# A change to a kernel

A Trainium2 kernel in Tile for eight cores. Each change is traced through the code before it is run; then its result is given, and at the end why.

## The inputs

From the reference program:

~~~python
kernel_name = 'mk_conv_preact_d1_conv_nchw256_r2_d849b3'
_drawn_inputs = setup_float32
def setup_float32(seed: int=0):
    np.random.seed(seed)
    _w = jnp.asarray
    def _rec_inputs():
        import jax
        import jax.numpy as jnp
        _gk = jax.random.key(0)
        x = -0.0002091 + 1 * jax.random.normal(jax.random.fold_in(_gk, 1), (32, 128, 56, 56), jnp.float32)
        return x
    x = _rec_inputs()
    def _L0_conv_setup():
        import jax, jax.numpy as jnp
        import numpy as np
        THRESHOLD = 0.05
        def _quantize(weight, Wp, Wn):
            max_val = jnp.max(jnp.abs(weight))
            safe_max = jnp.where(max_val > 0, max_val, jnp.ones_like(max_val))
            w_norm = jnp.where(max_val > 0, weight / safe_max, weight)
            delta = THRESHOLD * jnp.max(jnp.abs(w_norm))
            tern = jnp.where(w_norm > delta, 1.0, jnp.where(w_norm < -delta, -1.0, 0.0)).astype(weight.dtype)
            wq = jnp.where(tern > 0, Wp[0] * tern, jnp.where(tern < 0, Wn[0] * tern, tern))
            return wq
        key = jax.random.key(0)
        k1, k2, k3 = jax.random.split(key, 3)
        x = jax.random.normal(k1, (32, 128, 56, 56), dtype=jnp.float32)
        weight = jax.random.normal(k2, (128, 128, 3, 3), dtype=jnp.float32) * 0.05
        bias = jax.random.normal(k3, (128,), dtype=jnp.float32) * 0.01
        Wp = jnp.ones((1,), dtype=jnp.float32)
        Wn = jnp.ones((1,), dtype=jnp.float32)
        return {'x': x, 'weight': weight, 'bias': bias, 'Wp': Wp, 'Wn': Wn}
    _L0_conv_all = _L0_conv_setup()
    _L0_conv_in = {k: v for k, v in _L0_conv_all.items() if k in ('weight', 'bias', 'Wp', 'Wn')}
    del _L0_conv_all
    return {'x': x, 'L0_conv_weight': _L0_conv_in['weight'], 'L0_conv_bias': _L0_conv_in['bias'], 'L0_conv_Wp': _L0_conv_in['Wp'], 'L0_conv_Wn': _L0_conv_in['Wn']}
def setup_float32(seed=0):
    import zlib
    import numpy as np
    out = dict(_drawn_inputs(seed))
    spreads = {}
    factors = {'L0_conv_bias': 174.019}
    for name, (base, spread) in spreads.items():
        noise = np.random.default_rng([zlib.crc32(name.encode()), seed]).standard_normal(out[name].shape)
        drawn = base * np.exp(spread * noise) if base else spread * noise
        out[name] = jnp.asarray(drawn.astype(out[name].dtype))
    for name, factor in factors.items():
        out[name] = (out[name] * factor).astype(out[name].dtype)
    return out
def setup_inputs():
    return {k: jnp.asarray(v).astype(jnp.bfloat16) for k, v in setup_float32(0).items()}
~~~

## The kernel

This version passes the check below.

~~~python
import math
import numpy as np
import concourse.bass as bass
from concourse import mybir
from concourse.masks import make_identity
from concourse.libnrt import ArmIdentity, get_fabric
BF = mybir.dt.bfloat16
F32 = mybir.dt.float32
ACT = mybir.ActivationFunctionType
ALU = mybir.AluOpType
AX = mybir.AxisListType
ET = mybir.EngineType
N_CORES = 8
NS = 4
H = 56
HW = H * H
CH = 8 * H
NCH = HW // CH
PW = H + 2
EPS = 1e-5
THR = float(np.float32(0.05))
WH = 128 * 9 // 2
SW = 64
UNITS = [[(0, 5), (5, 5), (10, 6), (16, 6), (22, 6), (28, 7), (35, 7), (42, 7), (49, 7)]] + [[(8 * i, 8) for i in range(7)]] * 3
ROUNDS = [(0, r, n, 2 if r < 28 else 1) for r, n in UNITS[0]]
ROUNDS += [(1, r, n, 1) for r, n in UNITS[1]]
ROUNDS += [(2, r, n, 1) for r, n in ((0, 8), (8, 16), (24, 16), (40, 16))]
ROUNDS += [(3, r, n, 1) for r, n in ((0, 16), (16, 16), (32, 24))]
SLOT = [0, 1, 2, 0]
PART = [0, 0, 1, 1]
DUMMY_A, DUMMY_C = 20, 14
def input_shard_spec():
    return {"x": (("core_a", "core_b", "hbm"), None, None, None)}
_BY_LOGICAL = {}
def _chip(arm):
    if not _BY_LOGICAL:
        for k in range(128):
            a = ArmIdentity(k, n=128)
            _BY_LOGICAL[a.logical] = a.pa
    base = arm.logical - arm.logical % N_CORES
    return [_BY_LOGICAL[base + r] for r in range(N_CORES)]
def kernel(tc, ins, outs):
    nc = tc.nc
    x, w, bias = ins["x"], ins["L0_conv_weight"], ins["L0_conv_bias"]
    wp, wn = ins["L0_conv_Wp"], ins["L0_conv_Wn"]
    xv = x.rearrange("n c h w -> n c (h w)")
    ov = outs[0].rearrange("(r n) c h w -> n c r (h w)", n=NS)
    fabric = get_fabric()
    with tc.sbuf_pool(name="const", bufs=1) as cp, \
         tc.sbuf_pool(name="work", bufs=2) as wk, \
         tc.psum_pool(name="ps", bufs=5) as pp, \
         tc.psum_pool(name="ps1", bufs=1) as pt:
        xr = cp.tile([128, NS, HW], BF, name="xr")
        recv = cp.tile([128, 3, 7, HW], BF, name="recv")
        wraw = cp.tile([128, 128 * 9 + 2], BF, name="wraw")
        wq = cp.tile([128, 9, 128], BF, name="wq")
        wT = cp.tile([128, 9, 128], BF, name="wT")
        wb = cp.tile([128, 9, 128], BF, name="wb")
        wa = cp.tile([128, 9, 128], BF, name="wa")
        ident = cp.tile([128, 128], BF, name="ident")
        gm = cp.tile([128, 128], F32, name="gm")
        gmq = cp.tile([128, 128], F32, name="gmq")
        gmb = cp.tile([128, 128], BF, name="gmb")
        gmqb = cp.tile([128, 128], BF, name="gmqb")
        gsel = cp.tile([128, 32], F32, name="gsel")
        diag = cp.tile([128, 128], BF, name="diag")
        onesb = cp.tile([128, 128], BF, name="onesb")
        biasb = cp.tile([128, 1], BF, name="biasb")
        wpn = cp.tile([128, 2], BF, name="wpn")
        wpnf = cp.tile([128, 2], F32, name="wpnf")
        biasf = cp.tile([128, 1], F32, name="biasf")
        epst = cp.tile([128, 1], F32, name="epst")
        thr2 = cp.tile([128, 2], F32, name="thr2")
        junk = cp.tile([128, 7, CH], BF, name="junk")
        junkv = cp.tile([128, CH], BF, name="junkv")
        sq3 = cp.tile([128, CH], BF, name="sq3")
        sq6 = cp.tile([128, CH], BF, name="sq6")
        mx = cp.tile([128, 1], F32, name="mx")
        nm = cp.tile([128, 1], F32, name="nm")
        ex2 = cp.tile([128, 1], F32, name="ex2")
        mall = cp.tile([128, 1], F32, name="mall")
        dpn = cp.tile([128, 2], F32, name="dpn")
        asum = cp.tile([128, 6], F32, name="asum")
        xns = [cp.tile([128, PW * PW], BF, name=f"xn{i}") for i in range(2)]
        tpa = pt.tile([128, 3, 128], BF, name="tpa")
        tpb = pt.tile([128, 6, 128], BF, name="tpb")
        sm = pt.tile([128, 512], F32, name="sm")
        warm = pp.tile([128, 8, H], F32, name="cps")[:].rearrange("p a b -> p (a b)")[:, 0:128]
        xs, xq = (pp.tile([128, 8, H], F32, name="cps")[:].rearrange("p a b -> p (a b)")[:, 0:SW] for _ in range(2))
        def stats_chunk(st, j, i, c):
            nc.vector.bn_stats(out=st[:, i, :], in_=xr[:, j, c * CH:(c + 1) * CH])
        def chunk0(c):
            return xr[:, 0, c * CH:(c + 1) * CH]
        def square_act(c, o, hi=CH):
            nc.scalar.activation(out=junk[:, o, :hi], in_=chunk0(c)[:, :hi], func=ACT.Square, accum_out=asum[:, o:o + 1])
        def square_dve(c, o, lo):
            nc.vector.scalar_tensor_tensor(out=junkv[:, lo:], in0=chunk0(c)[:, lo:], scalar=1.0, in1=chunk0(c)[:, lo:],
                                           op0=ALU.mult, op1=ALU.mult, accum_out=asum[:, o:o + 1])
        def sum_pe(to, src, lhsT, lo=0, hi=CH // SW, first=False, last=False):
            for i in range(lo, hi):
                nc.tensor.matmul(to, lhsT=lhsT[:], rhs=src[:, i * SW:(i + 1) * SW], start=first and i == 0,
                                 stop=last and i == CH // SW - 1)
        def moments(mv, st, n):
            nc.vector.bn_aggr(out=mv, in_=st[:, :n, :].rearrange("p a b -> p (a b)"))
            nc.vector.scalar_tensor_tensor(out=mv[:, 1:2], in0=mv[:, 0:1], scalar=mv[:, 0:1], in1=mv[:, 1:2],
                                           op0=ALU.mult, op1=ALU.add)
        def coefs(gp):
            gs = wk.tile([128, 2], F32, name="gs")
            nc.vector.tensor_copy(gs[:], gp)
            ng = wk.tile([128, 4], F32, name="ng")
            nc.vector.scalar_tensor_tensor(out=ng[:, 0:1], in0=gs[:, 0:1], scalar=gs[:, 0:1], in1=gs[:, 1:2],
                                           op0=ALU.mult, op1=ALU.subtract)
            nc.scalar.activation(out=ng[:, 1:2], in_=ng[:, 0:1], func=ACT.Sqrt, bias=epst[:], scale=-1.0)
            nc.vector.reciprocal(out=ng[:, 2:3], in_=ng[:, 1:2])
            return gs, ng
        def nbias(gs, ng):
            nc.vector.scalar_tensor_tensor(out=ng[:, 3:4], in0=gs[:, 0:1], scalar=-1.0, in1=ng[:, 2:3],
                                           op0=ALU.mult, op1=ALU.mult)
        def xview(j):
            return xr[:, j, :].rearrange("p (h w) -> p h w", w=H)
        def pad(j):
            return xns[j % 2][:].rearrange("p (h w) -> p h w", w=PW)
        def norm_act(j, ng, a, b):
            nc.scalar.activation(out=pad(j)[:, 1 + a:1 + b, 1:57], in_=xview(j)[:, a:b, :], func=ACT.Identity,
                                 bias=ng[:, 3:4], scale=ng[:, 2:3])
        def conv(j, r, n):
            ps = pp.tile([128, 8, H], F32, name="cps")
            for k in range(9):
                kh, kw = divmod(k, 3)
                nc.tensor.matmul(ps[:, :n, :], lhsT=wq[:, k, :], rhs=pad(j)[:, r + kh:r + kh + n, kw:kw + H],
                                 start=(k == 0), stop=(k == 8))
            return ps
        def split_unit(r, n):
            m = (n + 1) // 2
            parts = [(r, r + m), (r + m, r + n)]
            banks = [pp.tile([128, 8, H], F32, name="cps")[:, :b - a, :] for a, b in parts]
            def tap(k, w, src, dr, dc):
                for (a, b), ps in zip(parts, banks):
                    nc.tensor.matmul(ps, lhsT=w, rhs=src[:, a + dr:b + dr, dc:dc + H], start=(k < 0), stop=(k == 8))
            tap(-1, ident[:], xview(0), 0, 0)
            def taps():
                for k in range(9):
                    tap(k, wq[:, k, :], pad(0), k // 3, k % 3)
                nc.scalar.activation(out=xview(0)[:, r:r + m, :], in_=banks[0], func=ACT.Identity, bias=biasf[:])
                return nc.vector.tensor_scalar(out=xview(0)[:, r + m:r + n, :], in0=banks[1], scalar1=biasf[:],
                                               scalar2=None, op0=ALU.add)
            return taps
        def evac(j, r, n, ps):
            xc = xr[:, j, r * H:(r + n) * H]
            return nc.vector.scalar_tensor_tensor(out=xc, in0=ps[:, :n, :].rearrange("p a b -> p (a b)"),
                                                  scalar=biasf[:], in1=xc, op0=ALU.add, op1=ALU.add)
        def load_last():
            q = HW // 4
            with tc.If(pid == 0) as root:
                nc.sync.dma_start(out=xr[:, 3, :], in_=xv[3, :, :])
            with root.Else():
                for i in range(4):
                    piece = nc.sync.dma_start(out=xr[:, 3, i * q:(i + 1) * q], in_=xv[3, :, i * q:(i + 1) * q])
                    tc.add_manual_dep(piece.ins, first_evacs[i].ins.name, mybir.DependencyInfo(
                        mybir.DependencyClass.Sync, mybir.DependencyReason.DATA), reason="send first")
        def dummy(n):
            for _ in range(n):
                nc.tensor.matmul(warm, lhsT=ident[:], rhs=ident[:], start=True, stop=True)
        with tc.manual_schedule(engines={ET.PE, ET.DVE, ET.Activation, ET.SP, ET.Pool}):
            def ld(eng, a, b):
                eng.dma_start(out=xr[:, 0, a * CH:b * CH], in_=xv[0, :, a * CH:b * CH])
            def col(v):
                return v.rearrange("(c o) -> c o", o=1)
            wf = w.rearrange("o i a b -> o (i a b)")
            nc.sync.dma_start(out=wraw[:, 0:WH], in_=wf[:, 0:WH])
            nc.scalar.dma_start(out=wraw[:, WH:2 * WH], in_=wf[:, WH:])
            ld(nc.sync, 0, 1)
            ld(nc.scalar, 1, 3)
            ld(nc.sync, 3, 5)
            nc.vector.memset(epst[:], EPS)
            nc.scalar.activation(out=dpn[:, 0:1], in_=epst[:], func=ACT.Sqrt)
            with nc.allow_non_contiguous_dma(reason="tiny parameter vectors"):
                nc.sync.dma_start(out=wpn[:, 1:2], in_=col(wn).to_broadcast([128, 1]))
                ld(nc.sync, 5, 7)
                nc.sync.dma_start(out=wpn[:, 0:1], in_=col(wp).to_broadcast([128, 1]))
                nc.sync.dma_start(out=xr[:, 1, :], in_=xv[1, :, :])
                nc.sync.dma_start(out=biasb[:], in_=col(bias))
            nc.sync.dma_start(out=xr[:, 2, :], in_=xv[2, :, :])
            pid = nc.sync.partition_id()
            nc.vector.memset(gsel[:], 0.25)
            nc.vector.memset(onesb[:], 1.0)
            nc.vector.memset(thr2[:, 0:1], THR)
            nc.vector.memset(thr2[:, 1:2], -THR)
            make_identity(nc, ident[:])
            nc.gpsimd.affine_select(out=gsel[:], in_=gsel[:], pattern=[[-4, 32]], compare_op=ALU.is_ge,
                                    fill=0.0, base=0, channel_multiplier=1)
            nc.gpsimd.affine_select(out=gsel[:], in_=gsel[:], pattern=[[4, 32]], compare_op=ALU.is_ge,
                                    fill=0.0, base=3, channel_multiplier=-1)
            gs4 = gsel[:].rearrange("p (g u) -> p g u", u=1).to_broadcast([128, 32, 4])
            def by_group(t):
                return t[:].rearrange("p (g u) -> p g u", u=4)
            nc.gpsimd.tensor_copy(out=by_group(gm), in_=gs4)
            nc.gpsimd.tensor_scalar(out=gmq[:], in0=gm[:], scalar1=float(HW), scalar2=0.0, op0=ALU.mult, op1=ALU.add)
            nc.gpsimd.tensor_copy(out=gmqb[:], in_=gmq[:])
            for t in xns:
                nc.vector.memset(t[:, 0:PW + 1], 0.0)
                nc.vector.memset(t[:, PW * PW - PW - 1:PW * PW], 0.0)
                edge = t[:, 2 * PW - 1:2 * PW - 1 + 56 * PW].rearrange("p (h w) -> p h w", w=PW)
                nc.vector.memset(edge[:, :, 0:2], 0.0)
            for _ in range(DUMMY_A):
                nc.tensor.matmul(warm, lhsT=onesb[:], rhs=onesb[:], start=True, stop=True)
            wv = wraw[:, 0:2 * WH].rearrange("o (i k) -> o i k", k=9)
            for k in range(9):
                nc.tensor.transpose(tpa[:, k, :] if k < 3 else tpb[:, k - 3, :], wv[:, :, k], ident[:])
            nc.vector.tensor_reduce(out=wraw[:, 2 * WH:2 * WH + 1], in_=wraw[:, 0:WH], axis=AX.X, op=ALU.max,
                                    apply_absolute_value=True)
            nc.vector.tensor_reduce(out=mx[:], in_=wraw[:, WH:2 * WH + 1], axis=AX.X, op=ALU.max,
                                    apply_absolute_value=True)
            nc.vector.tensor_copy(out=wT[:, 0:3, :], in_=tpa[:])
            nc.vector.tensor_scalar(out=diag[:], in0=ident[:], scalar1=mx[:], scalar2=None, op0=ALU.mult)
            nc.vector.tensor_copy(out=wT[:, 3:9, :], in_=tpb[:])
            nc.scalar.copy(by_group(gmb), gs4)
            square_act(0, 0)
            square_act(2, 1)
            square_act(1, 2)
            square_act(4, 3, 256)
            nc.scalar.copy(wpnf[:], wpn[:])
            square_act(5, 4)
            nc.gpsimd.tensor_tensor(out=sq3[:], in0=chunk0(3), in1=chunk0(3), op=ALU.mult)
            sum_pe(xs, chunk0(0), gmb, first=True)
            sum_pe(xs, chunk0(1), gmb, hi=2)
            nc.tensor.matmul(sm[:, 0:128], lhsT=onesb[:], rhs=diag[:], start=True, stop=True)
            sum_pe(xs, chunk0(1), gmb, lo=2)
            for c in range(2, 5):
                sum_pe(xs, chunk0(c), gmb)
            sum_pe(xs, chunk0(5), gmb)
            sum_pe(xs, chunk0(6), gmb, last=True)
            nc.vector.reduce_max(out=mall[:], in_=sm[:, 0:128], axis=AX.X)
            nc.vector.tensor_tensor(out=dpn[:], in0=mall[:].to_broadcast([128, 2]), in1=thr2[:], op=ALU.mult)
            square_dve(4, 5, 256)
            nc.vector.tensor_tensor(out=sq6[:], in0=chunk0(6), in1=chunk0(6), op=ALU.mult)
            sum_pe(xq, sq3, gmqb, first=True)
            sum_pe(xq, sq6, gmqb)
            nc.tensor.matmul(xq[:, 0:6], lhsT=gmq[:], rhs=asum[:], start=False, stop=True)
            nc.scalar.activation(out=junk[:, 5, 0:SW], in_=xs, func=ACT.Identity, scale=-1.0 / HW, accum_out=nm[:])
            nc.scalar.activation(out=junk[:, 6, 0:SW], in_=xq, func=ACT.Identity, scale=1.0 / (HW * HW), accum_out=ex2[:])
            taps = [split_unit(*t) for t in UNITS[0][:2]]
            dummy(DUMMY_C)
            def below(eng, src, a, b):
                eng.tensor_scalar(out=wb[:, a:b, :], in0=src[:, a:b, :], scalar1=dpn[:, 1:2],
                                  scalar2=wpnf[:, 1:2], op0=ALU.is_lt, op1=ALU.mult)
            def above(src, a, b):
                nc.vector.tensor_scalar(out=wa[:, a:b, :], in0=src[:, a:b, :], scalar1=dpn[:, 0:1],
                                        scalar2=wpnf[:, 0:1], op0=ALU.is_gt, op1=ALU.mult)
            def ternary(a, b):
                nc.vector.tensor_tensor(out=wq[:, a:b, :], in0=wa[:, a:b, :], in1=wb[:, a:b, :], op=ALU.subtract)
            below(nc.gpsimd, wT, 3, 6)
            below(nc.vector, wT, 0, 3)
            above(wT, 0, 9)
            ng = wk.tile([128, 4], F32, name="ng")
            nc.vector.scalar_tensor_tensor(out=ng[:, 0:1], in0=nm[:], scalar=nm[:], in1=epst[:], op0=ALU.mult,
                                           op1=ALU.subtract, reverse1=True)
            nc.scalar.activation(out=ng[:, 1:2], in_=ex2[:], func=ACT.Sqrt, bias=ng[:, 0:1])
            ternary(0, 3)
            below(nc.vector, wT, 6, 9)
            nc.vector.reciprocal(out=ng[:, 2:3], in_=ng[:, 1:2])
            nc.vector.tensor_scalar(out=pad(0)[:, 1:7, 1:57], in0=xview(0)[:, 0:6, :], scalar1=nm[:],
                                    scalar2=ng[:, 2:3], op0=ALU.add, op1=ALU.mult)
            nc.scalar.activation(out=ng[:, 3:4], in_=ng[:, 2:3], func=ACT.Identity, scale=nm[:])
            ternary(3, 6)
            ternary(6, 9)
            for a, b in [(6, 17)]:
                norm_act(0, ng, a, b)
            nc.scalar.copy(biasf[:], biasb[:])
            first_evacs = []
            for j in range(NS):
                if j == 2:
                    load_last()
                units = UNITS[j]
                todo = list(range(NCH))
                for u, (r, n) in enumerate(units):
                    if (j, u) == (0, 0):
                        done = taps[0]()
                        norm_act(0, ng, 17, 33)
                    elif (j, u) == (0, 1):
                        done = taps[1]()
                        norm_act(0, ng, 33, 49)
                        norm_act(0, ng, 49, 56)
                    else:
                        done = evac(j, r, n, conv(j, r, n))
                    if j == 0:
                        first_evacs.append(done)
                    if j + 1 == NS:
                        continue
                    if u == 0:
                        st = wk.tile([128, NCH, 6], F32, name="st")
                    if u >= len(units) - 7:
                        for c in todo[:2]:
                            stats_chunk(st, j + 1, c, c)
                        todo = todo[2:]
                    if u == len(units) - 4:
                        mv = wk.tile([128, 2], F32, name="mv")
                        moments(mv[:], st, NCH)
                    if u == len(units) - 3:
                        gp = sm[:, 138 + 2 * j:140 + 2 * j]
                        nc.tensor.matmul(gp, lhsT=gm[:], rhs=mv[:], start=True, stop=True)
                        gs, ng = coefs(gp)
                        nbias(gs, ng)
                        norm_act(j + 1, ng, 0, 28)
                        norm_act(j + 1, ng, 28, 56)
        groups = [list(range(N_CORES))]
        half = [(1, 4), (4, 8)]
        def px(r, n):
            return slice(r * H, (r + n) * H)
        for part in range(2):
            arrived, sent = (), ()
            rounds = [t for t in ROUNDS if PART[t[0]] == part]
            first = [sum(t[3] for t in rounds[:k]) for k in range(len(rounds))]
            used = sorted({SLOT[t[0]] for t in rounds})
            with tc.collective(replica_groups=groups, sems=sum(t[3] for t in rounds), stream=f"part{part}",
                               shared_outs=[recv[:, s, :, :] for s in used]) as cc:
                cc.wait_entry_barrier(synchronizes=[])
                for arm in tc.SwitchCoreId([ET.Pool], n=128):
                    rk = arm.logical % N_CORES
                    peers = _chip(arm)
                    root = peers[0]
                    masks = [fabric.get_dma_mask(p.rid, int(p.se_id), root.rid, int(root.se_id)) for p in peers]
                    for k, (j, r, n, ns) in enumerate(rounds):
                        if rk == 0:
                            for h, (lo, hi) in enumerate(half if ns == 2 else [(1, 8)]):
                                inc = sum(m.bit_count() for m in masks[lo:hi])
                                arrived += cc.wait_inc(cc.sems[first[k] + h], inc,
                                            acquire=[recv[:, SLOT[j], lo - 1:hi - 1, px(r, n)]]),
                        else:
                            h = 1 if ns == 2 and rk >= half[1][0] else 0
                            sent += cc.remote_dma(recv[:, SLOT[j], rk - 1, px(r, n)], xr[:, j, px(r, n)],
                                          remote_sem=cc.sems[first[k] + h], pid=root.pnc, routing_id=root.rid,
                                          dma_engine_mask=masks[rk]),
            def own(k):
                j, r, n, _ = rounds[k]
                nc.sync.dma_start(out=ov[j, :, 0, px(r, n)], in_=xr[:, j, px(r, n)])
            ahead = 2 if part == 0 else 0
            def put(k):
                j, r, n, ns = rounds[k]
                if k == 0:
                    own(0)
                if k < ahead:
                    own(k + 1)
                elif k > ahead:
                    own(k)
                for lo, hi in half if ns == 2 else [(1, 8)]:
                    nc.sync.dma_start(out=ov[j, :, lo:hi, px(r, n)], in_=recv[:, SLOT[j], lo - 1:hi - 1, px(r, n)])
            most = len(rounds) - part
            with tc.manual_schedule(engines={ET.SP}):
                with tc.If(pid == 0):
                    for k in range(most):
                        put(k)
                met = nc.sync.nop()
                for one in (arrived[:first[most]] if part else arrived) + sent:
                    tc.add_manual_dep(met.ins, one.ins.name, mybir.DependencyInfo(
                        mybir.DependencyClass.Sync, mybir.DependencyReason.DATA), reason="arrivals")
                if part:
                    with tc.If(pid == 0):
                        put(most)
~~~

## The check

Each version is built for the chip and then run in the instruction-level simulator with its race detector on. The run must end, and the outputs must be finite and agree with the reference within bounds. A version can fail by a data race, a semaphore race, a deadlock, NaN or inf, wrong values, a read of memory that it has not written, or a refusal by the build. The simulator fills memory that was never written with NaN and refuses most reads of bytes that still belong to an earlier tile. Tile gives a tile its slot at its first write; tiles of one tag take their slots in the order in which the code first writes them, while other ready work may be reordered; a deadlock over slots is found when the kernel is built.

## Change 1, to the kernel above

~~~diff
--- before.py
+++ after.py
@@ -20,6 +20,7 @@
 EPS = 1e-5
 THR = float(np.float32(0.05))
 WH = 128 * 9 // 2
+QP, QD = 512, 5 * CH + 368
 SW = 64
 UNITS = [[(0, 5), (5, 5), (10, 6), (16, 6), (22, 6), (28, 7), (35, 7), (42, 7), (49, 7)]] + [[(8 * i, 8) for i in range(7)]] * 3
 ROUNDS = [(0, r, n, 2 if r < 28 else 1) for r, n in UNITS[0]]
@@ -61,7 +62,6 @@
         gm = cp.tile([128, 128], F32, name="gm")
         gmq = cp.tile([128, 128], F32, name="gmq")
         gmb = cp.tile([128, 128], BF, name="gmb")
-        gmqb = cp.tile([128, 128], BF, name="gmqb")
         gsel = cp.tile([128, 32], F32, name="gsel")
         diag = cp.tile([128, 128], BF, name="diag")
         onesb = cp.tile([128, 128], BF, name="onesb")
@@ -72,9 +72,8 @@
         epst = cp.tile([128, 1], F32, name="epst")
         thr2 = cp.tile([128, 2], F32, name="thr2")
         junk = cp.tile([128, 7, CH], BF, name="junk")
-        junkv = cp.tile([128, CH], BF, name="junkv")
-        sq3 = cp.tile([128, CH], BF, name="sq3")
-        sq6 = cp.tile([128, CH], BF, name="sq6")
+        junkv = cp.tile([128, 2 * CH], BF, name="junkv")
+        psq = cp.tile([128, QP], F32, name="psq")
         mx = cp.tile([128, 1], F32, name="mx")
         nm = cp.tile([128, 1], F32, name="nm")
         ex2 = cp.tile([128, 1], F32, name="ex2")
@@ -91,11 +90,15 @@
             nc.vector.bn_stats(out=st[:, i, :], in_=xr[:, j, c * CH:(c + 1) * CH])
         def chunk0(c):
             return xr[:, 0, c * CH:(c + 1) * CH]
-        def square_act(c, o, hi=CH):
-            nc.scalar.activation(out=junk[:, o, :hi], in_=chunk0(c)[:, :hi], func=ACT.Square, accum_out=asum[:, o:o + 1])
-        def square_dve(c, o, lo):
-            nc.vector.scalar_tensor_tensor(out=junkv[:, lo:], in0=chunk0(c)[:, lo:], scalar=1.0, in1=chunk0(c)[:, lo:],
+        def square_act(a, b, o):
+            nc.scalar.activation(out=junk[:, o, :b - a], in_=xr[:, 0, a:b], func=ACT.Square, accum_out=asum[:, o:o + 1])
+        def square_dve(a, b, o):
+            nc.vector.scalar_tensor_tensor(out=junkv[:, :b - a], in0=xr[:, 0, a:b], scalar=1.0, in1=xr[:, 0, a:b],
                                            op0=ALU.mult, op1=ALU.mult, accum_out=asum[:, o:o + 1])
+        def square_pool(a, b):
+            n = (b - a) // 2
+            nc.gpsimd.tensor_tensor(out=psq[:], in0=xr[:, 0, a:b], in1=xr[:, 0, a:b], op=ALU.mult)
+            nc.gpsimd.tensor_tensor(out=psq[:, 0:n], in0=psq[:, 0:n], in1=psq[:, n:2 * n], op=ALU.add)
         def sum_pe(to, src, lhsT, lo=0, hi=CH // SW, first=False, last=False):
             for i in range(lo, hi):
                 nc.tensor.matmul(to, lhsT=lhsT[:], rhs=src[:, i * SW:(i + 1) * SW], start=first and i == 0,
@@ -110,6 +113,7 @@
             ng = wk.tile([128, 4], F32, name="ng")
             nc.vector.scalar_tensor_tensor(out=ng[:, 0:1], in0=gs[:, 0:1], scalar=gs[:, 0:1], in1=gs[:, 1:2],
                                            op0=ALU.mult, op1=ALU.subtract)
+            nc.vector.tensor_scalar(out=ng[:, 0:1], in0=ng[:, 0:1], scalar1=0.0, scalar2=None, op0=ALU.min)
             nc.scalar.activation(out=ng[:, 1:2], in_=ng[:, 0:1], func=ACT.Sqrt, bias=epst[:], scale=-1.0)
             nc.vector.reciprocal(out=ng[:, 2:3], in_=ng[:, 1:2])
             return gs, ng
@@ -196,7 +200,6 @@
                 return t[:].rearrange("p (g u) -> p g u", u=4)
             nc.gpsimd.tensor_copy(out=by_group(gm), in_=gs4)
             nc.gpsimd.tensor_scalar(out=gmq[:], in0=gm[:], scalar1=float(HW), scalar2=0.0, op0=ALU.mult, op1=ALU.add)
-            nc.gpsimd.tensor_copy(out=gmqb[:], in_=gmq[:])
             for t in xns:
                 nc.vector.memset(t[:, 0:PW + 1], 0.0)
                 nc.vector.memset(t[:, PW * PW - PW - 1:PW * PW], 0.0)
@@ -215,13 +218,13 @@
             nc.vector.tensor_scalar(out=diag[:], in0=ident[:], scalar1=mx[:], scalar2=None, op0=ALU.mult)
             nc.vector.tensor_copy(out=wT[:, 3:9, :], in_=tpb[:])
             nc.scalar.copy(by_group(gmb), gs4)
-            square_act(0, 0)
-            square_act(2, 1)
-            square_act(1, 2)
-            square_act(4, 3, 256)
+            square_act(0, CH, 0)
+            square_act(CH + QP, 3 * CH, 1)
+            square_act(3 * CH, 4 * CH, 2)
+            square_act(4 * CH, 5 * CH, 3)
             nc.scalar.copy(wpnf[:], wpn[:])
-            square_act(5, 4)
-            nc.gpsimd.tensor_tensor(out=sq3[:], in0=chunk0(3), in1=chunk0(3), op=ALU.mult)
+            square_act(5 * CH, QD, 4)
+            square_pool(CH, CH + QP)
             sum_pe(xs, chunk0(0), gmb, first=True)
             sum_pe(xs, chunk0(1), gmb, hi=2)
             nc.tensor.matmul(sm[:, 0:128], lhsT=onesb[:], rhs=diag[:], start=True, stop=True)
@@ -232,15 +235,6 @@
             sum_pe(xs, chunk0(6), gmb, last=True)
             nc.vector.reduce_max(out=mall[:], in_=sm[:, 0:128], axis=AX.X)
             nc.vector.tensor_tensor(out=dpn[:], in0=mall[:].to_broadcast([128, 2]), in1=thr2[:], op=ALU.mult)
-            square_dve(4, 5, 256)
-            nc.vector.tensor_tensor(out=sq6[:], in0=chunk0(6), in1=chunk0(6), op=ALU.mult)
-            sum_pe(xq, sq3, gmqb, first=True)
-            sum_pe(xq, sq6, gmqb)
-            nc.tensor.matmul(xq[:, 0:6], lhsT=gmq[:], rhs=asum[:], start=False, stop=True)
-            nc.scalar.activation(out=junk[:, 5, 0:SW], in_=xs, func=ACT.Identity, scale=-1.0 / HW, accum_out=nm[:])
-            nc.scalar.activation(out=junk[:, 6, 0:SW], in_=xq, func=ACT.Identity, scale=1.0 / (HW * HW), accum_out=ex2[:])
-            taps = [split_unit(*t) for t in UNITS[0][:2]]
-            dummy(DUMMY_C)
             def below(eng, src, a, b):
                 eng.tensor_scalar(out=wb[:, a:b, :], in0=src[:, a:b, :], scalar1=dpn[:, 1:2],
                                   scalar2=wpnf[:, 1:2], op0=ALU.is_lt, op1=ALU.mult)
@@ -251,6 +245,14 @@
                 nc.vector.tensor_tensor(out=wq[:, a:b, :], in0=wa[:, a:b, :], in1=wb[:, a:b, :], op=ALU.subtract)
             below(nc.gpsimd, wT, 3, 6)
             below(nc.vector, wT, 0, 3)
+            square_dve(QD, HW, 5)
+            for i in range(QP // 2 // SW):
+                nc.tensor.matmul(xq, lhsT=gmq[:], rhs=psq[:, i * SW:(i + 1) * SW], start=(i == 0), stop=False)
+            nc.tensor.matmul(xq[:, 0:6], lhsT=gmq[:], rhs=asum[:], start=False, stop=True)
+            nc.scalar.activation(out=junk[:, 5, 0:SW], in_=xs, func=ACT.Identity, scale=-1.0 / HW, accum_out=nm[:])
+            nc.scalar.activation(out=junk[:, 6, 0:SW], in_=xq, func=ACT.Identity, scale=1.0 / (HW * HW), accum_out=ex2[:])
+            taps = [split_unit(*t) for t in UNITS[0][:2]]
+            dummy(DUMMY_C)
             above(wT, 0, 9)
             ng = wk.tile([128, 4], F32, name="ng")
             nc.vector.scalar_tensor_tensor(out=ng[:, 0:1], in0=nm[:], scalar=nm[:], in1=epst[:], op0=ALU.mult,
~~~

### Trace

1. The diff, in order.
- Constants: `QP, QD = 512, 5 * CH + 368`, with CH = 448, so QD = 2608.
- Tiles: `gmqb`, `sq3` and `sq6` go. `junkv` grows to 896 columns. `psq` [128, 512] F32 is new.
- Helpers: `square_act` and `square_dve` now take pixel ranges. `square_pool` is new.
- `coefs`: a `tensor_scalar` with `ALU.min` on `ng[:, 0:1]`.
- Setup: the Pool copy into `gmqb` goes.
- Statistics: five ACT squares are re-cut and one `square_pool` added. The DVE square, the `xq` matmuls, `nm`, `ex2`, `taps` and the dummies move below the two `below` calls.

2. Do the pieces cover image 0 exactly once? ACT takes [0,448), [960,1344), [1344,1792), [1792,2240) and [2240,2608) into `asum` columns 0 to 4. Pool takes [448,960). DVE takes [2608,3136) into column 5. Lengths: 448+384+448+448+368+512+528 = 3136 = HW. There is no gap or overlap. All six `asum` columns are written before `rhs=asum[:]` reads them.

3. Widths. `junk[:, o, :b - a]` has at most 448 of 448 columns. `junkv[:, :528]` fits 896. In `square_pool`, b - a = 512 matches `psq[:]`, n = 256, and the add reads [0:256] and [256:512]. Slots `junk[:, 5]` and `junk[:, 6]` stay with the later ACT reads. The input ranges lie inside what `ld` fetches: chunks 1 and 2 for Pool, 5 and 6 for DVE.

4. The folded sum. After the add, `psq[:, 0:256]` holds pairwise sums of squares. The PE loop runs `QP // 2 // SW` = 4 trips: columns 0:64 with start=True, 64:128, 128:192, then 192:256 with start=False. All 256 folded columns are used, and the unfolded upper half is not counted twice. The last matmul adds `asum` into `xq[:, 0:6]` with stop=True. Its start flag is off and those columns were written by trip 0, so by the Trainium skill's PSUM page it accumulates there.

5. Scale. `gmq` is 0.25 × 3136 = 784 within a group. ACT sums the 64 columns with scale 1/HW², giving 0.25 × sumsq / 3136, the group mean square over four channels. `nm` is still minus the mean. The later `ng[:, 0:1]` is eps − nm², and Sqrt takes `ex2` plus that, near 1 for unit-variance input. The values match the former ones, with fp32 squares in place of the bf16 ones of `sq3` and `sq6`.

6. Operand rules. Pool multiplies bf16 SBUF by bf16 SBUF into F32 SBUF, then adds F32 in place; no PSUM is touched. Both matmul operands are F32, the pairing the kept `gmq`/`asum` matmul uses. The output is 64 columns, 256 bytes, inside one bank. The in-place add covers each partition's own columns, and each Pool core serves the same 16 partitions in both instructions. The dependency between the two is through tracked accesses of `psq`, which Tile orders, as it does the wait from the add to PE.

7. Could the in-place add corrupt itself? Output column c uses inputs c and c + 256; the output region and `in1` are disjoint, and `in0` coincides exactly with the output. Each element is read for its own result only, so no shifted overlap exists.

8. Stale names? `gmqb`, `sq3` and `sq6` have no remaining use: their readers were the removed `sum_pe(xq, ...)` lines. All calls to `square_act` and `square_dve` use three arguments in the new order. `below` is defined before its first call, and `above` before its own.

9. Queue order and deadlock, since five engines follow written order.
- DVE: `mall`, `dpn`, `below(0,3)`, `square_dve`, `above`. `below` waits on `wpnf`, which ACT writes after its fourth square; those squares wait only on loads and on `gs4`.
- Pool: `square_pool`, then `below(3,6)`, which needs `dpn`. `dpn` needs the `sm` matmul, itself after `diag` and the first `xs` sums; none needs Pool's later work.
- PE: `xs` to the end, then `xq`, which needs `psq` and `asum`. Column 5 needs DVE past `below(0,3)`, already free.
- ACT: `nm` and `ex2` wait on PE only; its Sqrt waits on DVE's `ng[:, 0:1]`, which needs `nm`.

No edge returns to a later instruction.

10. PSUM slots of tag `cps`, five. First writes: warm, xs, xq, then two banks of unit 0, filling five. Unit 1's banks need two freed slots. `xs` and `xq` have their last reads in the `nm` and `ex2` activations, which precede `taps` in text and do not depend on it. `warm` stays held for `dummy(DUMMY_C)`. That is enough: 3 + 2, then the slots of xs and xq. The move keeps this relative order. `below` and `square_dve` touch no PSUM, so no bank pairing is added.

11. Clamp in `coefs`. `ng[:, 0:1]` is mean² − E[x²], that is −variance. min with 0 leaves a true negative alone and caps rounding noise. ACT then takes sqrt(−ng + eps) ≥ sqrt(eps). Had max been written, every variance would vanish; it is min. The column is written by the preceding DVE instruction before the in-place read, and Tile tracks that dependency. ACT's read follows both.

12. Space. Per partition the change is −256 − 1792 + 896 + 2048 = +896 bytes. The large tiles total about 194,000 bytes against roughly 208 KiB (212,992), so there is ample room.

13. Weighing. The collective rounds and stores are untouched, and so is the order of `first_evacs`. The riskiest new access is PE reading `psq[:, 0:256]` after two Pool writes; the loop bound `QP // 2 // SW` keeps it inside the folded half, and the tile's tracked dependency orders it. No fault emerges from the printed lines; the forecast is that the version passes, with residual doubt about builder refusals of a new operand form.

Verdict before the run: it passes the check (chance of passing: 92 in 100).

### Result

The version passed the check.

## Why change 1 passed

A near version read memory that it had not written, or went out of bounds:

~~~text
concourse.bass_interp.WorkerFailure: Worker process crashed during simulation: 1 (exit code 1), 2 (exit code 1), 3 (exit code 1), 4 (exit code 1), 5 (exit code 1), 6 (exit code 1), 7 (exit code 1), 8 (exit code 1)
Worker 1 raised RuntimeError: Attempt to read data for sbuf tensor asum_134 (id: 34) accessed memory that's partially uninitialized
(The other workers' errors are in this exception's `raised`, and on stderr.)
~~~

From that version to this one:

~~~diff
--- before.py
+++ after.py
@@ -236,11 +236,4 @@
             nc.vector.reduce_max(out=mall[:], in_=sm[:, 0:128], axis=AX.X)
             nc.vector.tensor_tensor(out=dpn[:], in0=mall[:].to_broadcast([128, 2]), in1=thr2[:], op=ALU.mult)
-            for i in range(QP // 2 // SW):
-                nc.tensor.matmul(xq, lhsT=gmq[:], rhs=psq[:, i * SW:(i + 1) * SW], start=(i == 0), stop=False)
-            nc.tensor.matmul(xq[:, 0:6], lhsT=gmq[:], rhs=asum[:], start=False, stop=True)
-            nc.scalar.activation(out=junk[:, 5, 0:SW], in_=xs, func=ACT.Identity, scale=-1.0 / HW, accum_out=nm[:])
-            nc.scalar.activation(out=junk[:, 6, 0:SW], in_=xq, func=ACT.Identity, scale=1.0 / (HW * HW), accum_out=ex2[:])
-            taps = [split_unit(*t) for t in UNITS[0][:2]]
-            dummy(DUMMY_C)
             def below(eng, src, a, b):
                 eng.tensor_scalar(out=wb[:, a:b, :], in0=src[:, a:b, :], scalar1=dpn[:, 1:2],
@@ -254,4 +247,11 @@
             below(nc.vector, wT, 0, 3)
             square_dve(QD, HW, 5)
+            for i in range(QP // 2 // SW):
+                nc.tensor.matmul(xq, lhsT=gmq[:], rhs=psq[:, i * SW:(i + 1) * SW], start=(i == 0), stop=False)
+            nc.tensor.matmul(xq[:, 0:6], lhsT=gmq[:], rhs=asum[:], start=False, stop=True)
+            nc.scalar.activation(out=junk[:, 5, 0:SW], in_=xs, func=ACT.Identity, scale=-1.0 / HW, accum_out=nm[:])
+            nc.scalar.activation(out=junk[:, 6, 0:SW], in_=xq, func=ACT.Identity, scale=1.0 / (HW * HW), accum_out=ex2[:])
+            taps = [split_unit(*t) for t in UNITS[0][:2]]
+            dummy(DUMMY_C)
             above(wT, 0, 9)
             ng = wk.tile([128, 4], F32, name="ng")
~~~

The place where it could most easily break is `asum[:, 5:6]`. The five `square_act` calls fill columns 0 to 4. The only writer of column 5 is `square_dve(QD, HW, 5)`, through `accum_out=asum[:, o:o + 1]`, and the matmul with `rhs=asum[:]` reads all six columns.

In the near version that matmul stood before `square_dve`. Tile derives dependencies from the accesses in the order they are written, so the read had no earlier write of column 5 to wait for; the later write could only be ordered after the read. The message names `asum` as "partially uninitialized", which fits five written columns out of six. It does not name the column, but the lines leave no other.

This version moves the `xq` matmuls, the `nm` and `ex2` activations, `taps` and the dummies below `square_dve(QD, HW, 5)`. Column 5 is now a true dependency from DVE to PE. It closes no cycle: `square_dve` follows the `below` call for `wT, 0, 3` on DVE, which needs `dpn` and `wpnf`, and neither needs `xq`.

The deciding rule comes from the code's order and the Tile dependency tracking; the message confirms it. In the first kernel `square_dve(4, 5, 256)` already preceded the matmul.

The trace in hindsight. Step 2 decided it: the seven ranges sum to 3136 and "All six `asum` columns are written before `rhs=asum[:]` reads them". It quoted no ordering line; step 9 supplied the edge with "Column 5 needs DVE past `below(0,3)`". Step 13 ranked the `psq` read as riskiest, while the near run shows that the `asum` read was the place that could break. The recount agrees: QD 2608, 528 columns for DVE, +896 bytes, about 194,000 bytes in total. The pass settles step 13's doubt about a builder refusal; it settles nothing about the chip, which was not run.

To carry over. When partial sums are re-split over engines and gathered in one tile, list the writer of each column and check that every one is written in the code above the instruction that reads the whole tile, because a writer placed below it gives the read nothing to wait for.
